# A change to a kernel

A Trainium2 kernel in raw Bass. Each change is traced through the code before it is run; then its result is given, and at the end why.

## The inputs

From the reference program:

~~~python
kernel_name = 'mk_metaformer_d1_conv_nchw512_r4_e4b340'
~~~

The reference program's inputs, by name, type and shape:

~~~text
x: float32 [16, 128, 32, 32]
L0_conv_Wq: float32 [8, 128, 16]
L0_conv_Wk: float32 [8, 128, 16]
L0_conv_Wv: float32 [8, 128, 16]
L0_conv_Wproj: float32 [128, 128]
L0_conv_bproj: float32 [128]
L0_ffn_w_gating: float32 [128, 16]
L0_ffn_w1: float32 [16, 128, 512]
L0_ffn_w2: float32 [16, 512, 128]
~~~

## The kernel

This version passes the check below. Parts that the changes do not touch are left out, as marked.

~~~python
from contextlib import ExitStack
import concourse.bass as bass
from concourse import mybir
FP32 = mybir.dt.float32
BF16 = mybir.dt.bfloat16
I32 = mybir.dt.int32
ALU = mybir.AluOpType
ACT = mybir.ActivationFunctionType
AX = mybir.AxisListType
P = 128
B, C, T = 16, 128, 1024
H, D = 8, 16
HG = 4
G = H // HG
TB = T // P
HALF = T // 2
SCALE = 1.0 / float(D) ** 0.5
LN1_EPS, LN2_EPS = 1e-6, 1e-5
STAGES = G * 2
UNITS = TB * HG
# ... lines 21 to 27 left out
WEIGH_AT = [(0, None)] * UNITS
# ... lines 29 to 31 left out
Q_PART = (0, 0, 1, 1, 0, 2)
K_PART = (0, 1, 0, 1, 2, 0)
STACK = 16 * len(Q_PART)
MPARTS = 2
MROWS = MPARTS * HG
E = 16
HID = 512
HC = HID // P
CAP = T * 2 * 2 // E
GATE_EPS = 1e-9
REG = B * T + P
ROWW = C + 4
SKIP = 1 << 20
BLOCKS = 2 * B * T // P + E
# ... lines 46 to 60 left out
def metaformer(nc, x, wq, wk, wv, wproj, bproj, wgate, w1, w2, out):
    ctx = ExitStack()
    with ctx:
        def sb(name, shape, dt=FP32):
            return ctx.enter_context(nc.sbuf_tensor("sb_" + name, shape, dt))
        def sem(name):
            return ctx.enter_context(nc.semaphore(name))
        x_v = x.rearrange("b c h w -> b c (h w)")
        out_v = out.rearrange("b c h w -> b c (h w)")
        sorted_rows = nc.dram_tensor("sorted_rows", (E * REG + P, ROWW), FP32, kind="Internal").ap()
        expert_out = nc.dram_tensor("expert_out", (2 * B * T, C), FP32, kind="Internal").ap()
        table_dram = nc.dram_tensor("table_dram", (2, 3 * P), I32, kind="Internal").ap()
        arena_a = sb("arena_a", [P, PRING * HALF])
        probs = arena_a[:, :].rearrange("p (u t) -> p u t", u=PRING)
        w1_all = arena_a[:, :].rearrange("p (e h) -> p e h", e=E)
        y_in = arena_a[:, 0:4 * T].rearrange("p (s k j d) -> p s k j d", s=2, k=2, j=TB)
        o_buf = arena_a[:, 4 * T:6 * T].rearrange("p (s t) -> p s t", s=2)
        arena_b = sb("arena_b", [P, 2 * G * HG * T], BF16)
        stacks = arena_b[:, :].rearrange("p (o g h t) -> p o g h t", o=2, g=G, h=HG)
        qs, ks = stacks[:, 0], stacks[:, 1]
        w2_all = arena_b[:, :].bitcast(FP32).rearrange("p (e c d) -> p e c d", e=E, c=HC)
        arena_c = sb("arena_c", [P, 3 * T + 2 * T])
        parts = arena_c[:, 0:3 * T].bitcast(BF16).rearrange("p (o l t) -> p o l t", o=2, l=3)
        att = arena_c[:, 3 * T:5 * T].rearrange("p (g t) -> p g t", g=G)
        at = 0
# ... lines 86 to 92 left out
        x1_all = sb("x1_all", [P, B, T])
        x_in = sb("x_in", [P, T])
        xt = sb("xt", [P, TB, P])
        res = sb("res", [P, T])
# ... lines 97 to 101 left out
        qk_f = sb("qk_f", [P, 2, HALF])
        v_st = sb("v_st", [P, TB, H, D])
# ... lines 104 to 109 left out
        o_t = sb("o_t", [P, HALF // 32, 32])
        o_n = sb("o_n", [P, HALF // 32, 32])
        o_rec = sb("o_rec", [P, HALF // 32])
        m_red = sb("m_red", [P, 2, UNITS])
        m_neg = sb("m_neg", [P, 2, HG * HG])
        m_rest = sb("m_rest", [P, HG * HG])
        m_parts = sb("m_parts", [P, HG, MPARTS, HG], BF16)
        m_row = sb("m_row", [P, HALF], BF16)
# ... lines 118 to 129 left out
        before = counts[:, 0:TB * 3 * E].rearrange("p (j m e) -> p j m e", j=TB, m=3)
# ... lines 131 to 134 left out
        base = sb("base", [P, E])
        dest_f = sb("dest_f", [P, TB, 2])
        place = sb("place", [P, 2, TB], I32)
        pad_row = sb("pad_row", [P, ROWW])
        pad_place = sb("pad_place", [P, E], I32)
# ... lines 140 to 142 left out
        table = x_in[0:1, 0:6 * P].bitcast(I32).rearrange("o (n b) -> o n b", n=2)
        ident = sb("ident", [P, P])
        ident_b = sb("ident_b", [P, P], BF16)
        ones_b = sb("ones_b", [P, P], BF16)
        tri_b = sb("tri_b", [P, P], BF16)
        mean_m = tok[:, 0, :]
        neg_half = sb("neg_half", [P, TB])
        e_rev = sb("e_rev", [P, TB, E])
        reg_base = sb("reg_base", [P, E])
        part_no = sb("part_no", [P, 1])
        blk_no = sb("blk_no", [P, 3])
        ones_e = sb("ones_e", [P, E])
        iota_i = tok[:, 1:3, :].rearrange("p j c -> p (j c)").bitcast(I32)
        wq_in = o_t[:, 0:8, :].rearrange("p n d -> p (n d)").rearrange("p (o h d) -> p o h d", o=2, h=H)
        wq_r = sb("wq_r", [P, 2, P])
        wv_sb = sb("wv_sb", [P, H, D])
        wp_sb = sb("wp_sb", [P, G, C])
        bias = sb("bias", [P, C])
        wg_sb = sb("wg_sb", [P, E])
        wg_c = sb("wg_c", [P, E])
        banks = ctx.enter_context(nc.psum_tensor("banks", [P, 8, HALF], FP32))
        ps_score, ps_max = banks[:, 0:RING], banks[:, RING:2 * RING]
        ps_pv, misc = banks[:, 6], banks[:, 7]
# ... lines 166 to 171 stand in the diff
        x_loaded = sem("x_loaded")
        res_loaded = sem("res_loaded")
        xt_psum = sem("xt_psum")
        xt_copied = sem("xt_copied")
        ln1_stats = sem("ln1_stats")
        ln1_scale = sem("ln1_scale")
        xt_normed = sem("xt_normed")
        qk_psum = sem("qk_psum")
        qk_copied = sem("qk_copied")
        qk_parts = sem("qk_parts")
        stacked = [sem(f"stacked{g}") for g in range(G)]
        v_psum = sem("v_psum")
# ... lines 184 to 219 left out
        pads_ready = sem("pads_ready")
        pads_written = sem("pads_written")
# ... lines 222 to 230 left out
        w2_copied = sem("w2_copied")
        hid_psum = sem("hid_psum")
        hid_done = sem("hid_done")
        y_psum = sem("y_psum")
        dest_copied = sem("dest_copied")
        y_scaled = sem("y_scaled")
        y_stored = [sem(f"y_stored{s}") for s in range(WR)]
        y_loaded = [sem(f"y_loaded{s}") for s in range(2)]
        y_summed = sem("y_summed")
        yt_psum = sem("yt_psum")
        out_ready = sem("out_ready")
        out_stored = [sem(f"out_stored{s}") for s in range(2)]
# ... lines 243 to 249 stand in the diff
        @block.sync
        def _(sp):
            def load_x(b):
                wait_apart(sp, sp_passed, xt_psum, 2 * b)
                sp.dma_start(x_in[:, :], x_v[b] if isinstance(b, int) else x_v[bass.ds(b, 1)].rearrange(
                    "a c t -> (a c) t")).then_inc(x_loaded, 16)
            def load_res(b):
                wait_apart(sp, sp_passed, x1_stored, 16 * b)
                wait_apart(sp, sp_passed, lg_psum, b)
                wait_apart(sp, sp_passed, tt_psum, 2 * b)
                sp.dma_start(res[:, :], x_v[b] if isinstance(b, int) else x_v[bass.ds(b, 1)].rearrange(
                    "a c t -> (a c) t")).then_inc(res_loaded, 16)
            def stack(b, g):
                wait_apart(sp, sp_passed, qk_parts, 20 * (b + 1))
                wait_apart(sp, sp_passed, scores_ready, SLOTS * (b - 1) + 2 * UNITS * (g + 1))
                for o, part in ((0, Q_PART), (1, K_PART)):
                    for r, level in enumerate(part):
                        sp.dma_start(stacks[16 * r:16 * r + 16, o, g, :, :],
                                     parts[64 * g:64 * g + 64, o, level, :]).then_inc(stacked[g], 16)
            def load_m(b, s):
                g, half = s % STAGES // 2, s % 2
                wait_apart(sp, sp_passed, m_copied, STAGES * b + s + 1)
                sp.dma_start(qs[STACK:STACK + MROWS, g, :, half * HALF:(half + 1) * HALF],
                             m_row[STACK:STACK + MROWS, :].unsqueeze(1).to_broadcast([MROWS, HG, HALF])).then_inc(
                    m_loaded, 16)
            def store_x1(b):
                wait_apart(sp, sp_passed, x1_ready, 2 * (b + 1))
# ... lines 277 to 289 stand in the diff
            stack(0, 0)
            load_x(1)
            load_m(0, 0)
            def batch(b, first, last):
                stack(b, 1)
                if not first:
                    store_x1(b - 1)
                load_m(b, 1)
                if not last:
                    wait_apart(sp, sp_passed, xt_psum, 2 * (b + 2))
                    if not (isinstance(b, int) and b + 2 >= B):
                        load_x(b + 2)
                load_m(b, 2)
                if not last:
                    stack(b + 1, 0)
                load_res(b)
                load_m(b, 3)
                if not last:
                    load_m(b, 4)
            batch(0, True, False)
            with sp.Fori(1, B - 2) as b:
                batch(b, False, False)
            batch(B - 2, False, False)
            batch(B - 1, False, True)
            sp.wait_ge(pv_done, 32 * B)
# ... lines 315 to 320 stand in the diff
            sp.wait_ge(tab_out, 32)
            sp.dma_start(table[:, :, :], table_dram.rearrange("(o n) b -> o n b", o=1)).then_inc(tab_in, 16)
            sp.wait_ge(tab_in, 16)
            sp.wait_ge(scattered, 256 * B)
            sp.wait_ge(pads_written, 16 * (E + 1))
            sp.wait_ge(pj_psum, 2 * B)
            def load_block(r, s):
                i = XR * r + s
                row = sp.value_load(table[0:1, 1, i:i + 1] if isinstance(i, int) else table[0:1, 1, bass.ds(i, 1)],
                                    min_val=0, max_val=E * REG)
                wait_apart(sp, sp_passed, y_scaled, i - XR + 1)
                wait_apart(sp, sp_passed, dest_copied, i - XR + 1)
                sp.dma_start(blk_in[:, s, :], sorted_rows[bass.ds(row, P), :]).then_inc(blk_loaded[s], 16)
# ... lines 334 to 340 left out
            def load_y(r, s):
                b = 2 * r + s
                wait_apart(sp, sp_passed, yt_psum, 2 * (b - 1))
                for k in range(2):
                    sp.dma_start(y_in[:, s, k], expert_out[bass.ds(k * B * T + b * T, T), :].rearrange(
                        "(j p) d -> p j d", p=P)).then_inc(y_loaded[s], 16)
            def store_out(r, s):
                b = 2 * r + s
                wait_apart(sp, sp_passed, out_ready, 2 * (b + 1))
                sp.dma_start(out_v[bass.ds(b, 1)].rearrange("a c t -> (a c) t"), o_buf[:, s, :]).then_inc(
# ... lines 351 to 353 left out
            with sp.Fori(0, B // 2 - 1) as r:
                for s in range(2):
                    load_y(r + 1, s)
                    store_out(r, s)
            for s in range(2):
                store_out(B // 2 - 1, s)
            for s in range(2):
                sp.wait_ge(out_stored[s], 16 * (B // 2))
        @block.gpsimd
        def _(gp):
            n = 0
            def step(inst):
# ... lines 366 to 384 stand in the diff
            step(nc.gpsimd.memset(neg_half[:, :], -0.5))
            step(nc.gpsimd.memset(ones_e[:, :], 1.0))
# ... lines 387 to 397 stand in the diff
                ([[0, TB], [-1, E]], E, 0, TB * E), ([[REG, E]], 0, 0, E),
                ([[P, TB], [B * T, 2]], 0, 1, TB * 2), ([[0, 1]], 0, 1, 1), ([[1, 3]], 0, 3, 3),
            ):
                step(nc.gpsimd.iota(iota_i[:, at_i:at_i + num], pattern=pattern, base=start, channel_multiplier=cm))
                at_i += num
            assert n == SETUP, n
            def ln_factors(b, which, eps, stats_done, done):
                wait_apart(gp, gp_passed, stats_done, 16 * (b + 1))
                nc.gpsimd.tensor_scalar(ln_var[:, which, :], mean_var[:, which, :, 1], 1.0, eps,
                                        ALU.mult, ALU.add).then_inc(done, 1)
                nc.gpsimd.tensor_scalar(neg_mean[:, which, :], mean_var[:, which, :, 0], -1.0, 0.0,
                                        ALU.mult, ALU.add).then_inc(done, 1)
                wait_apart(gp, gp_passed, done, 3 * b + 2)
                nc.gpsimd.tensor_tensor(out=rstd[:, which, :], in0=ln_var[:, which, :], in1=neg_half[:, :],
                                        op=ALU.pow).then_inc(done, 1)
                wait_apart(gp, gp_passed, done, 3 * b + 3)
            def normalise_x(b):
                ln_factors(b, 0, LN1_EPS, ln1_stats, ln1_scale)
                for j in range(TB):
                    nc.gpsimd.tensor_scalar(xt[:, j, :], xt[:, j, :], neg_mean[:, 0, j:j + 1], rstd[:, 0, j:j + 1],
                                            ALU.add, ALU.mult).then_inc(xt_normed, 1)
            def split_qk(b, i):
                o, half = i // 2, i % 2
                cols = slice(half * HALF, (half + 1) * HALF)
                f = qk_f[:, i % 2, :]
                if i == 0:
                    wait_apart(gp, gp_passed, stacked[1], 192 * b)
                    wait_apart(gp, gp_passed, stacked[0], 192 * b)
                done = 20 * b + 5 * i
                wait_apart(gp, gp_passed, qk_copied, 4 * b + i + 1)
                nc.gpsimd.tensor_scalar(parts[:, o, 0, cols], f, 1.0, 0.0, ALU.mult, ALU.add).then_inc(qk_parts, 1)
                for level in (1, 2):
                    wait_apart(gp, gp_passed, qk_parts, done + 2 * level - 1)
                    nc.gpsimd.tensor_tensor(out=f, in0=f, in1=parts[:, o, level - 1, cols],
                                            op=ALU.subtract).then_inc(qk_parts, 1)
                    wait_apart(gp, gp_passed, qk_parts, done + 2 * level)
                    nc.gpsimd.tensor_scalar(parts[:, o, level, cols], f, 1.0, 0.0,
                                            ALU.mult, ALU.add).then_inc(qk_parts, 1)
            def place_v(b, g):
                wait_apart(gp, gp_passed, v_copied, 2 * (b + 1))
                wait_apart(gp, gp_passed, pv_done, 32 * b - 32 + 16 * (g + 1))
                nc.gpsimd.tensor_scalar(v_pad[:, :, HG * g:HG * g + HG, 0:D], v_st[:, :, HG * g:HG * g + HG, :],
                                        1.0, 0.0, ALU.mult, ALU.add).then_inc(v_placed, 1)
            def add_bias(b):
                wait_apart(gp, gp_passed, res_loaded, 16 * (b + 1))
                r3 = res[:, :].rearrange("p (j c) -> p j c", j=TB)
                nc.gpsimd.tensor_tensor(out=r3, in0=r3, in1=bias[:, :].unsqueeze(1).to_broadcast([P, TB, C]),
                                        op=ALU.add).then_inc(res_ready, 1)
            def normalise_tokens(b):
                ln_factors(b, 1, LN2_EPS, ln2_stats, ln2_scale)
                wait_apart(gp, gp_passed, scattered, 256 * b)
                for j in range(TB):
                    nc.gpsimd.tensor_scalar(rows[:, 0, j, 0:C], tok[:, j, :], neg_mean[:, 1, j:j + 1],
                                            rstd[:, 1, j:j + 1], ALU.add, ALU.mult).then_inc(rows_normed, 1)
            def fold(out, tile, op, step, after):
                n, src = E // 2, tile
                while n:
                    dst = folds[:, :, 0:n] if n > 1 else out.unsqueeze(2)
                    step(nc.gpsimd.tensor_tensor(out=dst, in0=src[:, :, 0:n], in1=src[:, :, n:2 * n], op=op))
# ... lines 457 to 460 left out
            def place_rows(b):
                count = [0]
                def step(inst):
                    inst.then_inc(route_b, 1)
                    count[0] += 1
                def after():
                    wait_apart(gp, gp_passed, route_b, ROUTE_B * b + count[0])
# ... lines 468 to 470 left out
                wait_apart(gp, gp_passed, cs_taken, b + 1)
                wait_apart(gp, gp_passed, route_a, ROUTE_A * (b + 1))
                step(nc.gpsimd.tensor_tensor(out=tmp[:, :, :], in0=before[:, :, 0, :], in1=m1, op=ALU.mult))
# ... lines 474 to 481 left out
                step(nc.gpsimd.tensor_tensor(out=tmp2[:, :, :], in0=tmp2[:, :, :], in1=m2, op=ALU.mult))
# ... lines 483 to 485 left out
                wait_apart(gp, gp_passed, scattered, 256 * b)
                for k in range(2):
                    step(nc.gpsimd.tensor_scalar(small[:, 8 + k, :], small[:, 8 + k, :], float(CAP), None, ALU.is_lt))
                    after()
                    step(nc.gpsimd.tensor_tensor(out=small[:, 10 + k, :], in0=small[:, 3 + k, :], in1=small[:, 7, :],
                                                 op=ALU.mult))
                    after()
                    nc.gpsimd.tensor_tensor(out=rows[:, k, :, C + 1], in0=small[:, 10 + k, :],
                                            in1=small[:, 8 + k, :], op=ALU.mult).then_inc(routed_parts, 1)
                    nc.gpsimd.tensor_copy(rows_i[:, k, :, C], dest_f[:, :, k]).then_inc(routed_parts, 1)
                step(nc.gpsimd.tensor_tensor(out=base2[:, :], in0=base[:, :], in1=totals[:, 0, :], op=ALU.add))
                after()
                for k, mask, start in ((0, m1, base), (1, m2s, base2)):
# ... lines 499 to 501 left out
                    step(nc.gpsimd.tensor_tensor(out=tmp[:, :, :], in0=tmp[:, :, :], in1=mask, op=ALU.mult))
# ... lines 503 to 505 left out
                step(nc.gpsimd.tensor_tensor(out=base[:, :], in0=base2[:, :], in1=totals[:, 2, :], op=ALU.add))
                after()
                wait_apart(gp, gp_passed, routed_parts, 4 * (b + 1))
                nc.gpsimd.tensor_scalar(dest_f[:, :, :], dest_f[:, :, :], float(T), None,
                                        ALU.add).then_inc(dest_next, 1)
                nc.gpsimd.tensor_copy(place[:, :, :], small[:, 8:10, :]).then_inc(routed, 1)
                wait_apart(gp, gp_passed, dest_next, b + 1)
                assert count[0] == ROUTE_B, count
            def scatter(b, k):
                wait_apart(gp, gp_passed, routed, b + 1)
                wait_apart(gp, gp_passed, rows_copied, 2 * (b + 1))
                for j in range(TB):
                    nc.gpsimd.indirect_dma_start(
                        out=sorted_rows[:, :], out_offset=bass.IndirectOffsetOnAxis(ap=place[:, k, j:j + 1], axis=0),
# ... lines 520 to 527 stand in the diff
                if not first:
                    add_bias(b - 1)
                if not last:
                    normalise_x(b + 1)
                if not last:
                    for i in range(4):
                        split_qk(b + 1, i)
                if not first:
# ... lines 536 to 541 stand in the diff
                    scatter(b - 1, 1)
            batch(0, True, False)
# ... lines 544 to 560 stand in the diff
                nc.gpsimd.indirect_dma_start(
                    out=expert_out[:, :], out_offset=bass.IndirectOffsetOnAxis(ap=blk_dest[:, s % WR:s % WR + 1], axis=0),
                    in_=blk_y[:, s % WR, :], in_offset=None, bounds_check=2 * B * T - 1,
                    oob_is_err=False).then_inc(y_stored[s % WR], 16)
            with gp.Fori(0, BLOCKS // XR) as r:
                for s in range(XR):
                    scatter_y(r, s)
        @block.scalar
        def _(act):
            def exp_unit(b, u):
                wait(act, scores_ready, SLOTS * b + u + 1)
                if u % 4 == 0:
                    wait(act, pv_done, 32 * b + (u - PRING) // 4 + 1)
                nc.scalar.activation(probs[:, u % PRING, :], ps_score[:, u % RING, :], ACT.Exp,
                                     scale=SCALE).then_inc(exp_done, 1)
            def copy_xt(b, half):
                wait(act, xt_psum, 2 * b + half + 1)
                wait(act, v_psum, 2 * b)
                nc.scalar.activation(xt[:, 4 * half:4 * half + 4, :],
                                     misc[:, :].rearrange("p (j c) -> p j c", j=4), ACT.Copy).then_inc(xt_copied, 1)
            def copy_qk(b, i):
                wait(act, qk_psum, 4 * b + i + 1)
                wait(act, qk_parts, 20 * b + 5 * (i - 1))
                nc.scalar.activation(qk_f[:, i % 2, :], misc[:, :], ACT.Copy).then_inc(qk_copied, 1)
            def copy_v(b, half):
                wait(act, v_psum, 2 * b + half + 1)
                wait(act, v_placed, 2 * b)
                nc.scalar.activation(v_st[:, 4 * half:4 * half + 4, :, :].rearrange("p j h d -> p j (h d)"),
                                     misc[:, :].rearrange("p (j n) -> p j n", j=4), ACT.Copy).then_inc(v_copied, 1)
            def copy_m(b, s):
# ... lines 591 to 593 left out
                nc.scalar.activation(m_row[STACK:STACK + MROWS, :], misc[STACK:STACK + MROWS, :],
                                     ACT.Copy).then_inc(m_copied, 1)
            def copy_tokens(b, half):
                wait(act, tt_psum, 2 * b + half + 1)
                wait(act, rows_normed, TB * b)
                nc.scalar.activation(tok[:, 4 * half:4 * half + 4, :],
                                     misc[:, :].rearrange("p (j c) -> p j c", j=4), ACT.Copy).then_inc(tok_copied, 1)
# ... lines 601 to 603 left out
            def copy_rows(b, half):
                wait(act, rows_normed, TB * (b + 1))
                wait(act, scattered, 256 * b)
                js = slice(4 * half, 4 * half + 4)
# ... lines 608 to 664 left out
                nc.scalar.activation(hid[:, s % 2, :], ps_h[:, s % 2, :], ACT.Relu).then_inc(hid_done, 1)
            copy_block(0, 0)
            for s in range(XR):
                copy_block(0, s + 1)
                block_relu(0, s)
            with act.Fori(1, BLOCKS // XR - 1) as r:
                for s in range(XR):
                    copy_block(r, s + 1)
                    block_relu(r, s)
            for s in range(XR):
                if s < XR - 1:
                    copy_block(BLOCKS // XR - 1, s + 1)
# ... lines 677 to 699 stand in the diff
                nc.vector.tensor_reduce(out=m_red[:, s % 2, u:u + 1], in_=ps_max[:, m % SLOTS % RING, :], axis=AX.X,
                                        op=ALU.max).then_inc(max_taken, 1)
            def row_maxima(b, s):
                k = STAGES * b + s
                wait(dve, max_taken, UNITS * (k + 1))
                wait(dve, m_split, 3 * (k - 1))
                nc.vector.tensor_reduce(out=m_neg[:, s % 2, :],
                                        in_=m_red[:, s % 2, :].rearrange("p (n s) -> p n s", s=2),
                                        axis=AX.X, op=ALU.max, negate=True).then_inc(m_ready, 1)
            def split_m(b, s, step):
                k = STAGES * b + s
                neg = m_neg[:, s % 2, :].rearrange("p (t h) -> p t h", t=HG)
                rest = m_rest[:, :].rearrange("p (t h) -> p t h", t=HG)
# ... lines 713 to 717 left out
                if step == 1:
                    nc.vector.tensor_tensor(out=rest, in0=neg, in1=m_parts[:, :, 0, :],
                                            op=ALU.subtract).then_inc(m_split, 1)
                if step == 2:
                    nc.vector.tensor_copy(m_parts[:, :, 1, :], rest).then_inc(m_split, 1)
            def divide(b, s, step):
# ... lines 724 to 729 left out
                if step == 1:
                    nc.vector.reciprocal(o_rec[:, :], o_t[:, :, D]).then_inc(norm_steps, 1)
                if step == 2:
                    nc.vector.tensor_tensor(out=o_n[:, :, 0:D], in0=o_t[:, :, 0:D],
                                            in1=o_rec[:, :].unsqueeze(2).to_broadcast([P, HALF // 32, D]),
                                            op=ALU.mult).then_inc(norm_steps, 1)
                if step == 3:
                    wait(dve, pj_psum, 2 * b if s >= 0 else 2 * (b - 1))
                    nc.vector.transpose(att[:, g, half * HALF:(half + 1) * HALF],
# ... lines 739 to 747 left out
            def add_residual(b, half):
                cols = slice(half * HALF, (half + 1) * HALF)
                wait(dve, pj_psum, 2 * b + half + 1)
                wait(dve, res_ready, b + 1)
                nc.vector.tensor_tensor(out=x1[:, cols], in0=misc[:, :], in1=res[:, cols],
# ... lines 753 to 755 left out
            def choose(b):
                count = [0]
                def step(inst):
                    inst.then_inc(route_a, 1)
                    count[0] += 1
# ... lines 761 to 765 left out
                nc.vector.tensor_tensor(out=gat[:, :, :], in0=misc[:, 0:TB * E].rearrange("p (j e) -> p j e", j=TB),
                                        in1=wide(rstd[:, 1, :]), op=ALU.mult).then_inc(lg_taken, 1)
                wait(dve, lg_taken, b + 1)
                step(nc.vector.tensor_reduce(out=small[:, 0, :], in_=gat[:, :, :], axis=AX.X, op=ALU.max))
                after()
                nc.vector.tensor_tensor(out=gat[:, :, :], in0=gat[:, :, :], in1=wide(small[:, 0, :]),
                                        op=ALU.subtract).then_inc(gate_shifted, 1)
            def choose_experts(b):
                count = [1]
                def step(inst):
                    inst.then_inc(route_a, 1)
                    count[0] += 1
# ... lines 778 to 781 left out
                step(nc.vector.tensor_reduce(out=small[:, 1, :], in_=tmp[:, :, :], axis=AX.X, op=ALU.add))
# ... lines 783 to 787 left out
                step(nc.vector.tensor_tensor(out=gat[:, :, :], in0=tmp[:, :, :], in1=wide(small[:, 2, :]), op=ALU.mult))
                yield
                after()
                for i, mask in ((0, m1), (1, m2)):
                    step(nc.vector.tensor_reduce(out=small[:, 3 + i, :], in_=gat[:, :, :], axis=AX.X, op=ALU.max))
# ... lines 793 to 798 left out
                    step(nc.vector.tensor_tensor(out=tmp[:, :, :], in0=tmp[:, :, :], in1=e_rev[:, :, :], op=ALU.mult))
                    yield
                    after()
                    step(nc.vector.tensor_reduce(out=small[:, 5, :], in_=tmp[:, :, :], axis=AX.X, op=ALU.max))
# ... lines 803 to 808 left out
                    if i == 0:
                        step(nc.vector.tensor_scalar(tmp[:, :, :], mask, -1.0, 1.0, ALU.mult, ALU.add))
                        yield
                        after()
                        step(nc.vector.tensor_tensor(out=gat[:, :, :], in0=gat[:, :, :], in1=tmp[:, :, :],
                                                     op=ALU.mult))
# ... lines 815 to 819 left out
                step(nc.vector.tensor_tensor(out=small[:, 6, :], in0=m1[:, :, 0], in1=m2[:, :, 0], op=ALU.mult))
                yield
                after()
                step(nc.vector.tensor_tensor(out=m2s[:, :, 0], in0=m2[:, :, 0], in1=small[:, 6, :], op=ALU.subtract))
# ... lines 824 to 832 left out
                after()
                step(nc.vector.tensor_scalar(small[:, 7, :], small[:, 7, :], GATE_EPS, None, ALU.add))
                yield
                after()
                step(nc.vector.reciprocal(small[:, 7, :], small[:, 7, :]))
                yield
                after()
                assert count[0] == ROUTE_A, count
            def copy_counts(b):
                wait(dve, cs_psum, b + 1)
                wait(dve, routed, b)
                nc.vector.tensor_copy(counts[:, :], misc[:, 0:TB * 3 * E + 3 * E]).then_inc(cs_taken, 1)
# ... lines 845 to 850 stand in the diff
                    row_maxima(0, 0)
                if 0 < m - UNITS < 4:
                    split_m(0, 0, m - UNITS - 1)
            def batch(b, first, last):
                for u in range(SLOTS):
                    m = u + LEAD
                    if not (last and m >= SLOTS):
                        take_max(b, m)
                    if m % UNITS == 0 and not (last and m > SLOTS):
                        row_maxima(b, m // UNITS - 1)
                    if 0 < m % UNITS < 4 and not (last and m > SLOTS + 4):
                        split_m(b, m // UNITS - 1, m % UNITS - 1)
# ... lines 863 to 902 left out
            nc.vector.tensor_scalar(pad_place[:, :], base[:, :], part_no[:, 0:1], None, ALU.add).then_inc(pads_ready, 1)
# ... lines 904 to 915 left out
            tab(nc.vector.tensor_tensor(out=rows_n, in0=base[:, :], in1=reg_base[:, :], op=ALU.subtract))
# ... lines 917 to 919 left out
            tab(nc.vector.tensor_tensor_scan(out=ends, data0=ones_e[:, :], data1=blocks_n, initial=0.0,
                                             op0=ALU.mult, op1=ALU.add))
            tab(nc.vector.tensor_tensor(out=le, in0=three(ends), in1=blk_no[:, :].unsqueeze(2).to_broadcast([P, 3, E]),
                                        op=ALU.is_le))
            tab(nc.vector.tensor_reduce(out=e_of, in_=le, axis=AX.X, op=ALU.add))
            tab(nc.vector.tensor_tensor(out=lb, in0=le, in1=three(blocks_n), op=ALU.mult))
            tab(nc.vector.tensor_reduce(out=before_of, in_=lb, axis=AX.X, op=ALU.add))
            tab(nc.vector.tensor_tensor(out=row_of, in0=blk_no[:, :], in1=before_of, op=ALU.subtract))
            tab(nc.vector.tensor_scalar(row_of, row_of, float(P), None, ALU.mult))
            tab(nc.vector.tensor_scalar(before_of, e_of, float(REG), None, ALU.mult))
            tab(nc.vector.tensor_tensor(out=row_of, in0=row_of, in1=before_of, op=ALU.add))
            tab(nc.vector.tensor_scalar(blk_i[:, 1, :], row_of, float(E * REG), None, ALU.min))
# ... lines 932 to 938 left out
            def experts_of(i):
                dve.reg_load(e_regs, table[0:1, 0, i:i + XR] if isinstance(i, int) else table[0:1, 0, bass.ds(i, XR)])
                return [dve.snap(reg, min_val=0, max_val=E - 1) for reg in e_regs]
            def copy_weights(i, s, e):
                wait(dve, hid_psum, i - WR + 1)
                nc.vector.tensor_copy(w1_blk[:, s % WR, :], w1_all[:, bass.ds(e, 1), :].rearrange(
                    "p a h -> p (a h)")).then_inc(w1_copied, 1)
                wait(dve, y_psum, i - WR + 1)
                nc.vector.tensor_copy(w2_blk[:, s % WR, :], w2_all[:, bass.ds(e, 1), :, :].rearrange(
                    "p a c d -> p (a c d)")).then_inc(w2_copied, 1)
            def scale_y(r, s):
# ... lines 950 to 954 left out
                nc.vector.tensor_scalar(blk_y[:, s % WR, :], ps_o[:, s % 2, 0:P], blk_in[:, s, C + 1:C + 2], None,
                                        ALU.mult).then_inc(y_scaled, 1)
# ... lines 957 to 974 left out
            def add_x1(r, s):
                b = 2 * r + s
                wait(dve, out_stored[s], 16 * r)
                for half in range(2):
                    cols = slice(half * HALF, (half + 1) * HALF)
                    wait(dve, yt_psum, 2 * b + half + 1)
                    res_b = (x1_all[:, b, cols] if isinstance(b, int) else x1_all[:, bass.ds(b, 1), cols].rearrange(
                        "p a t -> p (a t)"))
                    nc.vector.tensor_tensor(out=o_buf[:, s, cols], in0=ps_y[:, s, half, :], in1=res_b,
# ... lines 984 to 999 left out
        def _(pe):
            freed = [None]
            def misc_free(sem_, value):
                if freed[0] is not None:
                    pe.wait_ge(*freed[0])
                freed[0] = (sem_, value)
            def transpose_x(b, half):
                misc_free(xt_copied, 2 * b + half + 1)
                wait(pe, x_loaded, 16 * (b + 1))
                for j in range(4):
                    last = nc.tensor.transpose(misc[:, j * P:(j + 1) * P],
                                               x_in[:, (4 * half + j) * P:(4 * half + j + 1) * P], ident[:, :])
                last.then_inc(xt_psum, 1)
            def project_qk(b, i):
                o, half = i // 2, i % 2
                misc_free(qk_copied, 4 * b + i + 1)
                wait(pe, xt_normed, TB * (b + 1))
                nc.tensor.matmul(misc[:, :], wq_r[:, o, :], xt[:, 4 * half:4 * half + 4, :], start=True,
                                 stop=True).then_inc(qk_psum, 1)
            def project_v(b, half):
                misc_free(v_copied, 2 * b + half + 1)
                for j in range(4):
                    last = nc.tensor.matmul(misc[:, j * P:(j + 1) * P], xt[:, 4 * half + j, :], wv_sb[:, :, :],
                                            start=True, stop=True)
                last.then_inc(v_psum, 1)
            def max_unit(b, m):
# ... lines 1026 to 1032 left out
                nc.tensor.matmul(ps_max[:, m % SLOTS % RING, :], qs[0:STACK, g, h, half * HALF + t * P:half * HALF + (t + 1) * P],
                                 ks[0:STACK, g, h, kh * HALF:(kh + 1) * HALF], start=True,
                                 stop=True).then_inc(max_ready, 1)
            def rows_of_maxima(b, s):
                k = STAGES * b + s
                misc_free(m_copied, k + 1)
                wait(pe, m_split, 3 * (k + 1))
                for t in range(4):
                    last = nc.tensor.matmul(misc[STACK:STACK + MROWS, t * P:(t + 1) * P],
                                            m_parts[:, t, :, :].rearrange("p a h -> p (a h)"), ident_b[:, :],
                                            start=True, stop=True)
                last.then_inc(m_psum, 1)
            def score_unit(b, u):
                s = u // UNITS
                g, half = s // 2, s % 2
                i, h = u % UNITS // HG, u % HG
# ... lines 1049 to 1051 left out
                nc.tensor.matmul(ps_score[:, u % RING, :], ks[0:STACK + MROWS, g, h, i * P:(i + 1) * P],
                                 qs[0:STACK + MROWS, g, h, half * HALF:(half + 1) * HALF], start=True,
                                 stop=True).then_inc(scores_ready, 1)
            def weigh(b, n, part):
# ... lines 1056 to 1058 left out
                if part == 0:
# ... lines 1060 to 1063 left out
                cols = slice(part * HALF // 2, (part + 1) * HALF // 2)
                for h in range(HG):
                    last = nc.tensor.matmul(ps_pv[32 * h:32 * h + 32, cols], v_pad[:, i, HG * g + h, :],
                                            probs[:, (4 * n + h) % PRING, cols], start=(i == 0 and part == 0),
                                            stop=(i == TB - 1), skip_group_check=True)
                if part:
                    last.then_inc(pv_done, 1)
            def project_out(b, half):
                misc_free(x1_ready, 2 * b + half + 1)
                wait(pe, norm_steps, 16 * (b + 1))
                for j in range(4):
                    for g in range(G):
                        last = nc.tensor.matmul(misc[:, j * P:(j + 1) * P],
                                                att[:, g, (4 * half + j) * P:(4 * half + j + 1) * P],
                                                wp_sb[:, g, :], start=(g == 0), stop=(g == G - 1))
                last.then_inc(pj_psum, 1)
            def transpose_tokens(b, half):
                misc_free(tok_copied, 2 * b + half + 1)
                wait(pe, x1_ready, 2 * b + half + 1)
                for j in range(4):
                    last = nc.tensor.transpose(misc[:, j * P:(j + 1) * P],
                                               x1[:, (4 * half + j) * P:(4 * half + j + 1) * P], ident[:, :])
                last.then_inc(tt_psum, 1)
            def logits(b):
                misc_free(lg_taken, b + 1)
                for j in range(TB):
                    last = nc.tensor.matmul(misc[:, j * E:(j + 1) * E], x1[:, j * P:(j + 1) * P], wg_c[:, :],
                                            start=True, stop=True)
                last.then_inc(lg_psum, 1)
            def count_tokens(b):
                w = 3 * E
                misc_free(cs_taken, b + 1)
                wait(pe, masks_ready, b + 1)
                nc.tensor.matmul(misc[:, 0:TB * w], tri_b[:, :], masks_b[:, :, :], start=True, stop=False)
                for d in range(1, TB):
                    nc.tensor.matmul(misc[:, d * w:TB * w], ones_b[:, :], masks_b[:, 0:TB - d, :], start=False,
                                     stop=(d == TB - 1))
                for j in range(TB):
# ... lines 1102 to 1113 stand in the diff
            project_v(0, 1)
            for m in range(LEAD):
# ... lines 1116 to 1121 stand in the diff
                    if u % 2 == 0:
                        if not (last and u + LEAD >= SLOTS):
                            max_unit(b, u + LEAD)
                        score_unit(b, u)
                    else:
                        score_unit(b, u)
                        if not (last and u + LEAD >= SLOTS):
                            max_unit(b, u + LEAD)
                    n, part = WEIGH_AT[u % UNITS]
                    if part is not None and not (first and u // UNITS * 8 + n < 0):
                        weigh(b, u // UNITS * 8 + n, part)
                    if not last:
# ... lines 1134 to 1178 left out
            def transpose_block(r, s):
# ... lines 1180 to 1182 left out
                nc.tensor.transpose(ps_xt[:, s % 2, 0:P], blk_in[:, s % XR, 0:C], ident[:, :]).then_inc(blk_tr, 1)
# ... lines 1184 to 1216 left out
            def transpose_y(r, s):
# ... lines 1218 to 1220 left out
                for j in range(TB):
                    last = nc.tensor.transpose(ps_y[:, s, j // 4, j % 4 * P:(j % 4 + 1) * P], y_in[:, s, 0, j, :],
                                               ident[:, :])
# ... lines 1224 to 1252 left out
~~~

## The check

Each version is built for the chip and then run in the instruction-level simulator with its race detector on. The run must end, and the outputs must be finite and agree with the reference within bounds. A version can fail by a data race, a semaphore race, a deadlock, NaN or inf, wrong values, a read of memory that it has not written, or a refusal by the build. The simulator fills memory that was never written with NaN and refuses most reads of bytes that still belong to an earlier tile. The race detector takes semaphore waits and drains, with what follows from them, as order. Queue order serves between TensorE's matmuls and transposes, except in the row-tile case below; on another engine it does not order a compute instruction's write after an earlier compute instruction's read, whatever the distance. It also counts as data races, when nothing orders them, two engines on one PSUM bank and 32-partition quadrant, reads included; two matmuls from different row tiles of one tiling mode into one bank and quadrant; and two Pool instructions in which different Q7 cores both read or both write the same 16 partitions, the cores being counted from each operand's start partition. A wait on an engine's compute instruction covers its earlier compute instructions. Most reads of SBUF or PSUM bytes last written under another tensor's name are refused, padding included.

## Change 1, to the kernel above

~~~diff
--- before.py
+++ after.py
@@ -166,6 +166,7 @@
         ps_h, ps_o, ps_xt = banks[:, 0:2], banks[:, 2:4], banks[:, 6:8]
         ps_y = banks[:, 0:4].rearrange("p (s h) t -> p s h t", s=2)
         setup = sem("setup")
+        key_rows = sem("key_rows")
         setup_v = sem("setup_v")
         weights_in = sem("weights_in")
         wg_mean = sem("wg_mean")
@@ -243,7 +244,9 @@
         gp_passed = sem("gp_passed")
         sp_passed = sem("sp_passed")
         dve_passed = sem("dve_passed")
-        SETUP = 27
+        SETUP = 21
+        SETUP_IDENT, SETUP_WP = 2, 3
+        KEY_ROWS = G * (1 + MPARTS)
         WEIGHTS = (2 + 1 + H + 1 + 1) * 16
         END_BLOCKS = BLOCKS - 1
         block = ctx.enter_context(nc.Block())
@@ -277,13 +280,13 @@
                 dst = x1_all[:, b, :] if isinstance(b, int) else x1_all[:, bass.ds(b, 1), :].rearrange(
                     "p a t -> p (a t)")
                 sp.dma_start(dst, x1[:, :]).then_inc(x1_stored, 16)
+            sp.dma_start(x_in[:, :], x_v[0]).then_inc(x_loaded, 16)
             for o, w in ((0, wq), (1, wk)):
                 sp.dma_start(wq_in[:, o], w.rearrange("h c d -> c h d")).then_inc(weights_in, 16)
-            sp.dma_start(x_in[:, :], x_v[0]).then_inc(x_loaded, 16)
             sp.dma_start(wv_sb[:, :, :], wv.rearrange("h c d -> c h d")).then_inc(weights_in, 16)
             sp.dma_start(bias[:, :], bproj.rearrange("(a c) -> a c", a=1).to_broadcast([P, C])).then_inc(weights_in, 16)
             sp.dma_start(wg_sb[:, :], wgate).then_inc(weights_in, 16)
-            sp.wait_ge(setup, SETUP)
+            sp.wait_ge(setup, SETUP_WP)
             for h in range(H):
                 q = 32 * (h % HG)
                 sp.dma_start(wp_sb[q:q + D, h // HG, :], wproj[h * D:(h + 1) * D, :]).then_inc(weights_in, 16)
@@ -315,6 +318,12 @@
             sp.dma_start(w1_all, w1.rearrange("e d h -> d e h")).then_inc(w1_loaded, 16)
             sp.dma_start(w2_all, w2.rearrange("e (c p) d -> p e c d", p=P)).then_inc(w2_loaded, 16)
             store_x1(B - 1)
+            sp.wait_ge(setup, SETUP)
+            sp.dma_start(sorted_rows[E * REG:E * REG + P, :], pad_row[:, :]).then_inc(pads_written, 16)
+            sp.wait_ge(pads_ready, 1)
+            for e in range(E):
+                row = sp.value_load(pad_place[0:1, e:e + 1], min_val=0, max_val=E * REG)
+                sp.dma_start(sorted_rows[bass.ds(row, P), :], pad_row[:, :]).then_inc(pads_written, 16)
             sp.wait_ge(tab_steps, TAB_STEPS)
             for n in range(2):
                 sp.dma_start(table_dram[n].rearrange("(p c) -> p c", p=P), blk_i[:, n, :]).then_inc(tab_out, 16)
@@ -366,19 +375,19 @@
                 nonlocal n
                 n += 1
                 inst.then_inc(setup, 1)
-            def eye(t, view, pattern, cm, base_, op, fill):
+            def eye(view, pattern, cm, base_, op, fill):
                 gp.wait_ge(setup, n)
                 step(nc.gpsimd.affine_select(out=view, in_=view, compare_op=op, fill=fill, base=base_,
                                              pattern=pattern, channel_multiplier=cm))
             step(nc.gpsimd.memset(ident[:, :], 0.0))
-            eye(ident, ident[:, :], [[-1, P]], 1, 0, ALU.not_equal, 1.0)
+            eye(ident[:, :], [[-1, P]], 1, 0, ALU.not_equal, 1.0)
+            step(nc.gpsimd.memset(wp_sb[:, :, :], 0.0))
             step(nc.gpsimd.memset(ident_b[:, :], 0.0))
-            eye(ident_b, ident_b[:, :], [[-1, P]], 1, 0, ALU.not_equal, 1.0)
+            eye(ident_b[:, :], [[-1, P]], 1, 0, ALU.not_equal, 1.0)
             step(nc.gpsimd.memset(ones_b[:, :], 1.0))
             step(nc.gpsimd.memset(tri_b[:, :], 1.0))
-            eye(tri_b, tri_b[:, :], [[1, P]], -1, 0, ALU.is_gt, 0.0)
+            eye(tri_b[:, :], [[1, P]], -1, 0, ALU.is_gt, 0.0)
             step(nc.gpsimd.memset(mean_m[:, :], 1.0 / C))
-            step(nc.gpsimd.memset(wp_sb[:, :, :], 0.0))
             step(nc.gpsimd.memset(v_pad[:, :, :, :], 1.0))
             step(nc.gpsimd.memset(o_n[:, :, :], 0.0))
             step(nc.gpsimd.memset(rows[:, :, :, C + 2:ROWW], 0.0))
@@ -387,11 +396,6 @@
             step(nc.gpsimd.memset(pad_row[:, :], 0.0))
             gp.wait_ge(setup, n)
             step(nc.gpsimd.memset(pad_row[:, C:C + 1].bitcast(I32), SKIP))
-            for g in range(G):
-                gp.wait_ge(setup, n)
-                step(nc.gpsimd.memset(ks[STACK:STACK + MROWS, g, :, :], 0.0))
-                for part in range(MPARTS):
-                    eye(ks, ks[STACK:STACK + MROWS, g, :, :], [[-1, HG], [0, T]], 1, -HG * part, ALU.not_equal, 1.0)
             at_i = 0
             gp.wait_ge(setup, n)
             for pattern, start, cm, num in (
@@ -520,8 +524,21 @@
                         in_=rows[:, k, j, :], in_offset=None).then_inc(scattered, 16)
             gp.wait_ge(weights_in, WEIGHTS)
             normalise_x(0)
-            for i in range(4):
-                split_qk(0, i)
+            rows_done = 0
+            gp.wait_ge(xt_normed, TB)
+            for g in range(G):
+                indicator = ks[STACK:STACK + MROWS, g, :, :]
+                if g:
+                    gp.wait_ge(key_rows, rows_done)
+                nc.gpsimd.memset(indicator, 0.0).then_inc(key_rows, 1)
+                rows_done += 1
+                for part in range(MPARTS):
+                    gp.wait_ge(key_rows, rows_done)
+                    nc.gpsimd.affine_select(out=indicator, in_=indicator, compare_op=ALU.not_equal, fill=1.0,
+                                            base=-HG * part, pattern=[[-1, HG], [0, T]],
+                                            channel_multiplier=1).then_inc(key_rows, 1)
+                    rows_done += 1
+            gp.wait_ge(key_rows, rows_done)
             place_v(0, 0)
             def batch(b, first, last):
                 place_v(b, 1)
@@ -536,6 +553,8 @@
                     normalise_tokens(b - 1)
                 if not last:
                     place_v(b + 1, 0)
+                if last:
+                    add_bias(b)
                 if not first:
                     place_rows(b - 1)
                     scatter(b - 1, 0)
@@ -544,17 +563,10 @@
             with gp.Fori(1, B - 1) as b:
                 batch(b, False, False)
             batch(B - 1, False, True)
-            add_bias(B - 1)
             normalise_tokens(B - 1)
             place_rows(B - 1)
             scatter(B - 1, 0)
             scatter(B - 1, 1)
-            gp.wait_ge(pads_ready, 1)
-            gp.dma_start(sorted_rows[E * REG:E * REG + P, :], pad_row[:, :]).then_inc(pads_written, 16)
-            for e in range(E):
-                nc.gpsimd.indirect_dma_start(
-                    out=sorted_rows[:, :], out_offset=bass.IndirectOffsetOnAxis(ap=pad_place[:, e:e + 1], axis=0),
-                    in_=pad_row[:, :], in_offset=None).then_inc(pads_written, 16)
             def scatter_y(r, s):
                 wait_apart(gp, gp_passed, y_scaled, XR * r + s + 1)
                 wait_apart(gp, gp_passed, dest_copied, XR * r + s + 1)
@@ -677,23 +689,6 @@
                 block_relu(BLOCKS // XR - 1, s)
         @block.vector
         def _(dve):
-            dve.wait_ge(setup, SETUP)
-            at_i = 0
-            for dst, num in ((e_rev[:, :, :].rearrange("p j e -> p (j e)"), TB * E), (reg_base[:, :], E),
-                             (dest_f[:, :, :].rearrange("p j k -> p (j k)"), TB * 2), (part_no[:, :], 1),
-                             (blk_no[:, :], 3)):
-                nc.vector.tensor_copy(dst, iota_i[:, at_i:at_i + num]).then_inc(setup_v, 1)
-                at_i += num
-            nc.vector.tensor_copy(base[:, :], iota_i[:, TB * E:TB * E + E]).then_inc(setup_v, 1)
-            dve.wait_ge(weights_in, WEIGHTS)
-            for o in range(2):
-                nc.vector.tensor_copy(wq_r[:, o, :].rearrange("c (g d h) -> c g d h", g=G, d=D),
-                                      wq_in[:, o].rearrange("c (g h) d -> c g d h", g=G)).then_inc(setup_v, 1)
-            dve.wait_ge(wg_mean, 1)
-            nc.vector.tensor_tensor(out=wg_c[:, :], in0=misc[:, 0:E], in1=wg_sb[:, :],
-                                    op=ALU.subtract).then_inc(setup_v, 1)
-            dve.wait_ge(setup_v, 9)
-            nc.vector.tensor_scalar(wg_c[:, :], wg_c[:, :], -1.0, None, ALU.mult).then_inc(setup_v, 1)
             def take_max(b, m):
                 s, u = m // UNITS, m % UNITS
                 wait(dve, max_ready, SLOTS * b + m + 1)
@@ -845,6 +840,35 @@
             for j in range(TB):
                 norm_stats(0, 0, xt_copied, ln1_stats, j)
             norm_means(0, 0, ln1_stats)
+            dve.wait_ge(setup, SETUP)
+            at_i = 0
+            for dst, num in ((e_rev[:, :, :].rearrange("p j e -> p (j e)"), TB * E), (reg_base[:, :], E),
+                             (dest_f[:, :, :].rearrange("p j k -> p (j k)"), TB * 2), (part_no[:, :], 1),
+                             (blk_no[:, :], 3)):
+                nc.vector.tensor_copy(dst, iota_i[:, at_i:at_i + num]).then_inc(setup_v, 1)
+                at_i += num
+            nc.vector.tensor_copy(base[:, :], iota_i[:, TB * E:TB * E + E]).then_inc(setup_v, 1)
+            dve.wait_ge(weights_in, WEIGHTS)
+            for o in range(2):
+                nc.vector.tensor_copy(wq_r[:, o, :].rearrange("c (g d h) -> c g d h", g=G, d=D),
+                                      wq_in[:, o].rearrange("c (g h) d -> c g d h", g=G)).then_inc(setup_v, 1)
+            dve.wait_ge(wg_mean, 1)
+            nc.vector.tensor_tensor(out=wg_c[:, :], in0=misc[:, 0:E], in1=wg_sb[:, :],
+                                    op=ALU.subtract).then_inc(setup_v, 1)
+            dve.wait_ge(setup_v, 9)
+            nc.vector.tensor_scalar(wg_c[:, :], wg_c[:, :], -1.0, None, ALU.mult).then_inc(setup_v, 1)
+            for i in range(4):
+                o, half = i // 2, i % 2
+                cols = slice(half * HALF, (half + 1) * HALF)
+                f = qk_f[:, i % 2, :]
+                dve.wait_ge(qk_copied, i + 1)
+                nc.vector.tensor_copy(parts[:, o, 0, cols], f).then_inc(qk_parts, 1)
+                for level in (1, 2):
+                    dve.wait_ge(qk_parts, 5 * i + 2 * level - 1)
+                    nc.vector.tensor_tensor(out=f, in0=f, in1=parts[:, o, level - 1, cols],
+                                            op=ALU.subtract).then_inc(qk_parts, 1)
+                    dve.wait_ge(qk_parts, 5 * i + 2 * level)
+                    nc.vector.tensor_copy(parts[:, o, level, cols], f).then_inc(qk_parts, 1)
             for m in range(LEAD):
                 take_max(0, m)
                 if m == UNITS:
@@ -1102,12 +1126,13 @@
                     last = nc.tensor.matmul(misc[:, TB * w:(TB + 1) * w], ones_b[:, :], masks_b[:, j, :],
                                             start=(j == 0), stop=(j == TB - 1))
                 last.then_inc(cs_psum, 1)
+            pe.wait_ge(setup, SETUP_IDENT)
+            transpose_x(0, 0)
+            transpose_x(0, 1)
             pe.wait_ge(setup, SETUP)
             pe.wait_ge(weights_in, WEIGHTS)
+            misc_free(setup_v, 10)
             nc.tensor.matmul(misc[:, 0:E], mean_m[:, :], wg_sb[:, :], start=True, stop=True).then_inc(wg_mean, 1)
-            pe.wait_ge(setup_v, 10)
-            transpose_x(0, 0)
-            transpose_x(0, 1)
             for i in range(4):
                 project_qk(0, i)
             project_v(0, 0)
@@ -1116,6 +1141,7 @@
                 max_unit(0, m)
                 if m == 37:
                     rows_of_maxima(0, 0)
+            pe.wait_ge(key_rows, KEY_ROWS)
             def batch(b, first, last):
                 freed[0] = (m_copied, STAGES * b + 1)
                 for u in range(SLOTS):
~~~

### Trace

Step 1. The hunks, in order.
- New semaphore `key_rows`.
- `SETUP` 27 to 21; new `SETUP_IDENT` 2, `SETUP_WP` 3, `KEY_ROWS` 6.
- SP: the first `x_in` load goes ahead of the weights; the `wp_sb` loads wait for `SETUP_WP`.
- SP: pad writes to `sorted_rows` move here, using `pad_place`, `pad_row` and `pads_written`.
- Pool: `eye` loses an argument; the `wp_sb` memset becomes third; the `ks` rows leave setup.
- Pool: `split_qk(0, i)` goes; indicator rows of `ks` are written after `normalise_x(0)`.
- Pool: `add_bias(B - 1)` moves into the last batch, ahead of `place_rows(B - 2)`.
- Pool: pad DMAs removed.
- DVE: setup copies move behind the first statistics; the batch-0 split of `qk_f` into `parts` is added.
- PE: `transpose_x(0, *)` precedes the mean matmul in `misc`; a `key_rows` wait precedes the batches.

Step 2. Setup count. `ident` memset 1, select 2, `wp_sb` 3, `ident_b` 4 and 5, `ones_b` 6, `tri_b` 7 and 8, `mean_m` 9, `v_pad` 10, `o_n` 11, `rows` 12, `neg_half` 13, `ones_e` 14, `pad_row` 15 and 16, five iotas 21. `assert n == SETUP` holds. At 2 the identity is complete, because the select waited for the memset. At 3 the `wp_sb` memset is covered, so the later DMAs into it are ordered. All weight waits use the full 13*16 = 208, so the DMA order is immaterial.

Step 3. `misc` at the start on PE. `transpose_x(0, 0)` finds `freed` None. `transpose_x(0, 1)` waits `xt_copied` >= 1. `misc_free(setup_v, 10)` waits `xt_copied` >= 2, so ACT has finished reading before the mean matmul. `project_qk(0, 0)` then waits `setup_v` >= 10, which covers DVE's read of `misc[:, 0:E]` and both `wq_r` copies. No two engines share the bank unordered.

Step 4. Does the start deadlock? DVE statistics need `xt_copied`, which needs only `ident` and `x_in`. DVE then waits for `setup` 21, the weights and `wg_mean`; PE reaches `wg_mean` after `xt_copied` 2 and the same setup. Pool normalises after `ln1_stats` 16, signalled before DVE's setup block. PE projects, and ACT's `copy_qk(0, 2)` needs `qk_parts` 5 and `copy_qk(0, 3)` needs 10, both from DVE, which is already in its split loop. The chain moves. `neg_half` is ordered for Pool by `gp.wait_ge(setup, n)` before the iotas.

Step 5. The new DVE split. For i = 0: copy gives 1; wait 1, subtract gives 2; wait 2, copy gives 3; wait 3, subtract 4; wait 4, copy 5. For i = 3 the values run 16 to 20. Each in-place write of `f` follows a wait on the earlier read. All inputs are in SBUF from partition 0, and fp32 minus bf16 into fp32 is a legal DVE elementwise form. The values are those the Pool version forms.

Step 6. Can two engines' increments of `qk_parts` be confused? SP's first wait for 20 precedes `stacked` reaching 192, and Pool's `split_qk(1, 0)` waits both `stacked` at 192. Pool therefore starts from 20. ACT's `copy_qk(1, 0)` waits 15 (slot 0 last used by i = 2) and `copy_qk(1, 1)` waits 20. Pool touches each slot only after `qk_copied` 5 or 6. That closes reuse of `qk_f` and of `parts`.

Step 7. Overlays delayed by the move. `wq_in` lies in `o_t`, and `iota_i` and `mean_m` lie in `tok`. DVE's `dve.wait_ge(setup_v, 9)` covers its reads of `wq_in` and `iota_i` before it runs on, and PE's matmul on `mean_m` precedes `wg_mean`. `tok` is first overwritten after `tt_psum`, far downstream. `base`, `e_rev` and `dest_f` are written before any routing.

Step 8. Indicator rows, partitions 96 to 103. Operands starting at 96 count their Q7 cores from there, whereas `normalise_x` reaches that group with another core. Is there an unordered pair? Before: `gp.wait_ge(xt_normed, TB)`, which also covers the iotas. Inside: memset 1, select 2, select 3, wait 3, memset 4, selects 5 and 6, each waited. After: a wait for 6 ahead of `place_v(0, 0)`. Every neighbour is ordered.

Step 9. Readers of those rows. `max_unit` reads `ks[0:STACK]`, 0 to 95, and may run early. `score_unit` reads 0 to 103, only inside `batch`, after `pe.wait_ge(key_rows, KEY_ROWS)` with 6. Stack DMAs write rows 0 to 95. The overlay `w2_all` is loaded after `pv_done` 512, which follows PE's wait.

Step 10. `add_bias(15)` before `place_rows(14)`. It needs `res_loaded` 256; SP's `load_res(15)` needs `x1_stored` 240, `lg_psum` 15, `tt_psum` 30, and the earlier `load_m(15, 1)` and `load_m(15, 2)`. Does any of that need `place_rows(14)`? `copy_counts(14)` waits `routed` 14, given by `place_rows(13)`. `copy_rows(14)` waits `scattered` 256*14, from batch 13. `normalise_tokens(14)` stays ahead of `add_bias`. No printed wait closes a cycle; parts of the PE and ACT batch order are left out. In-place use of `res` follows its load.

Step 11. Pads on SP. `pad_row` is ready at `setup` 21 and `pad_place` at `pads_ready` 1. `pad_place[0, e]` is `base[e]` plus partition number 0, so P rows from `base[e]` are exactly the rows the indirect form named. The highest start, E*REG, plus P equals the tensor height, in bounds. Count: 17 DMAs give 272 = `16 * (E + 1)`. `pads_ready` is signalled on DVE before the table steps, so waiting for it ahead of `TAB_STEPS` adds no visible cycle.

Step 12. Pads against Pool's scatters. SP waits neither for `scattered` 4096 nor for its queue, so the last scatters and the pads can be in flight together. The Trainium skill says nothing orders DMAs except completion semaphores, even on one queue, so the removed Pool form had no data order here either. Do bytes meet? Tokens of expert e land below final `base[e]`, pads at and above it, and a region holds B*T + P rows, so expert regions stay apart. The lines that complete `place` are left out, as is any destination for a dropped second choice. If the detector counts the indirect output as the whole `sorted_rows[:, :]`, this pair would be a race; mutually unordered scatters with that same output argue against it. Readers wait for both `scattered` and `pads_written`.

Step 13. Weighing. The counts, the `misc` chain, the Q7 ordering and the split all close. The riskiest new access is SP's pad write beside Pool's scatters; disjoint rows from `base` separate them, and `sp.wait_ge(pads_written, 16 * (E + 1))` with the `scattered` wait closes it towards the reads. The forecast is a pass, with a data race there as the main alternative.

Verdict before the run: it passes the check (chance of passing: 80 in 100).

### Result

The version passed the check.

## Why change 1 passed

A near version failed with a data race:

~~~text
RaceCondition: Serialization hazard (Pool instruction with Q7 core 6 writing SBUF partitions 96-111 then Pool instruction with Q7 core 0 writing SBUF partitions 96-111): the earlier instruction is Pool instruction #37 and engine Pool is only synchronized with Pool instructions through #29 when the current instruction issues; two Q7 cores both reading, or both writing, the same 16 SBUF partitions at the same time can corrupt data and hang the Pool engine (seen on trn2 hardware). Make the Pool engine wait for the earlier instruction's completion before it issues the current one.
Earlier instruction:
[cut]
~~~

From that version to this one:

~~~diff
--- before.py
+++ after.py
@@ -526,6 +526,9 @@
             normalise_x(0)
             rows_done = 0
+            gp.wait_ge(xt_normed, TB)
             for g in range(G):
                 indicator = ks[STACK:STACK + MROWS, g, :, :]
+                if g:
+                    gp.wait_ge(key_rows, rows_done)
                 nc.gpsimd.memset(indicator, 0.0).then_inc(key_rows, 1)
                 rows_done += 1
@@ -536,4 +539,5 @@
                                             channel_multiplier=1).then_inc(key_rows, 1)
                     rows_done += 1
+            gp.wait_ge(key_rows, rows_done)
             place_v(0, 0)
             def batch(b, first, last):
~~~

The change moves the indicator rows of `ks` behind `normalise_x(0)`. That function's last eight Pool instructions write `xt[:, j, :]` from partition 0, so Q7 core 6 writes partitions 96 to 111. The memset of `ks[STACK:STACK + MROWS, g, :, :]` starts at 96, so core 0 writes there. The deciding rule is in the check and the message: two Pool instructions in which different cores write the same 16 partitions need a wait on completion. `gp.wait_ge(xt_normed, TB)` with TB = 8 supplies it.

The near version lacks that line. Its message has core 6 then core 0 on 96-111, with #37 as the earlier instruction and synchronization only through #29. The gap of eight matches the eight normalising writes. #29 is then likely the `pow` that Pool waited for, #37 the write for j = 7, and the current instruction the first indicator memset.

The last added wait, `gp.wait_ge(key_rows, rows_done)` with 6 before `place_v(0, 0)`, guards the reverse pair, core 0 then core 6. Removing it alone is not run. The wait under `if g:` separates writes by the same core 0 to different columns, so this core rule does not need it.

In the kernel before the change, `gp.wait_ge(setup, n)` stood before each indicator memset and again before the iotas.

The trace in hindsight. The forecast was right. Step 8 decided it: it names the start at 96, the other core used by `normalise_x`, the wait before the first memset and the wait for 6 before `place_v(0, 0)`. No step of it fails. Recounted: 21 setup steps, 208 for the weights, 10 on `setup_v`, 20 on `qk_parts`, 6 on `key_rows`, 272 on `pads_written`.

Step 13 ranked the pad writes as the riskiest access, while the near version broke at the place of step 8. The pass settles step 12's doubt for the detector only: SP's pads beside Pool's scatters are not reported. On a chip that rests on disjoint rows and is not run. Steps 10 and 12 rested partly on left-out lines.

To carry over. When Pool work on a slice that starts at a nonzero partition moves between Pool instructions that start at partition 0, work out each side's Q7 cores from the operand's start partition, and find a completion wait both before and after the moved block.
